# A change to a kernel

A Trainium2 kernel in raw Bass. Each change is traced through the code before it is run; then its result is given, and at the end why.

## The inputs

From the reference program:

~~~python
kernel_name = 'mk_vit_tower_cls_d1_tok_img768_r4_fd944c'
~~~

The reference program's inputs, by name, type and shape:

~~~text
x: float32 [16, 3, 96, 96]
cls_tok: float32 [1, 1, 192]
L0_tok_W: float32 [192, 3, 16, 16]
L0_tok_b: float32 [192]
L0_attn_W_q: float32 [192, 192]
L0_attn_W_k: float32 [192, 192]
L0_attn_W_v: float32 [192, 192]
L0_attn_W_o: float32 [192, 192]
L0_ffn_Wg: float32 [192, 8]
L0_ffn_bg: float32 [8]
L0_ffn_W1: float32 [8, 192, 768]
L0_ffn_b1: float32 [8, 768]
L0_ffn_W2: float32 [8, 768, 192]
L0_ffn_b2: float32 [8, 192]
~~~

## The kernel

This version passes the check below. Parts that the changes do not touch are left out, as marked.

~~~python
import concourse.bass as bass
from concourse import mybir
from contextlib import ExitStack, nullcontext
F32 = mybir.dt.float32
BF16 = mybir.dt.bfloat16
FP16 = mybir.dt.float16
F32R = mybir.dt.float32r
I32 = mybir.dt.int32
U32 = mybir.dt.uint32
ALU = mybir.AluOpType
ACT = mybir.ActivationFunctionType
AX = mybir.AxisListType
IMAGES = 16
SEQ = 37
GROUP = 3
TOK = GROUP * SEQ
N = IMAGES * SEQ
TILES = -(-N // TOK)
ROWS = [min(TOK, N - t * TOK) for t in range(TILES)]
D = 192
DA, DB = 128, D - 128
HEADS, HD = 12, 16
HG = 4
GROUPS = HEADS // HG
KC = 6
E = 8
F = 768
FC = F // 128
EPS = 1e-5
BLK = 128
CAP = -(-N // BLK) * BLK
MAXB = CAP // BLK
SPARE = E * CAP
NB = (2 * N - E) // BLK + E
MINB = -(-2 * N // BLK)
C_TOK, C_IDX, C_GATE, PAY = 256, 257, 259, 261
A_HI, A_LO, B_HI, B_LO, W2_HL = 0, F, 2 * F, 3 * F, 4 * F
WCOLS = 4 * F + FC * 2 * D
EARLY = 6
G0, G1, LG = 0, TOK, 2 * TOK
PC = HD + 1
BLOCK_WARM_UP = 18
WPARTS = 3
FH = F // 2
LAG = 3
T_EXP, T_ROW, T_LIVE, T_COLS = 0, NB, 2 * NB, 2 * NB + 1
class Region:
    def __init__(self, nc, at, end):
        self.nc, self.at, self.end = nc, at, end
    def __call__(self, name, shape, dt=F32):
        size = mybir.dt.size(dt)
        for n in shape[1:]:
            size *= n
        t = self.nc.alloc_sbuf_tensor_at(name, shape, dt, offset=self.at)
        self.at += -(-size // 32) * 32
        assert self.at <= self.end, (name, self.at, self.end)
        return t
def vit_block(nc, patches, w_tok, tok_rows, tok_sel, w_qkv_a, w_qkv_b, rope_cos, rope_sin, mask,
              ident, ident_half, head_mask, w_o_a, w_o_b, w_g_a, w_g_b, iota8, w1_a, w1_bb, w1_b, b1, w2, b2,
              before, ones_half, tok_ids, pad_rows, row_base, block_steps, lower8, block_ids, expert_ids, out):
    xs = nc.dram_tensor("dispatched", (SPARE + BLK, PAY), F32, kind="Internal").ap()
    ctx = ExitStack()
    with ctx:
        def sem(name):
            return ctx.enter_context(nc.semaphore(name))
        bank = [ctx.enter_context(nc.psum_tensor(f"bank{i}", [128, 512], F32)) for i in range(8)]
        slab = ctx.enter_context(nc.sbuf_tensor("slab", [128, (nc.sbuf_bytes_remaining - 64) // 4], F32))
        start = -(-(nc.sbuf_base - slab.shape[1] * 4) // 32) * 32
        top = nc.sbuf_base
        gates_bank = [bank[5]] * (TILES - 2) + [bank[1], bank[2]]
        keep = Region(nc, start, top)
# ... lines 72 to 74 left out
        woa_sb = keep("woa_sb", [DA, D])
        wob_sb = keep("wob_sb", [DB, D])
        wga_sb = keep("wga_sb", [DA, E])
        wgb_sb = keep("wgb_sb", [DB + 1, E])
        iota_sb = keep("iota_sb", [128, E])
        b2_sb = keep("b2_sb", [2 * E, D])
        before_sb = keep("before_sb", [TOK, TOK], BF16)
        onesh_sb = keep("onesh_sb", [TOK, 128], BF16)
        tokids_sb = keep("tokids_sb", [TOK, TILES], U32)
        rowbase_sb = keep("rowbase_sb", [128, E])
        steps_sb = keep("steps_sb", [128, MAXB])
        lower8_sb = keep("lower8_sb", [128, E, E])
        blockids_sb = keep("blockids_sb", [128, NB])
        b1lo_sb = keep("b1lo_sb", [E, F], F32R)
        h = keep("h", [TOK, TILES, D])
        stats = keep("stats", [TOK, TILES, 6])
        mv = keep("mv", [TOK, TILES, 2])
        veps = keep("veps", [TOK, TILES])
        rstd = keep("rstd", [TOK, TILES])
        nhalf = keep("nhalf", [128, 1])
        preload = keep("preload", [128, 1])
        ao_at = keep.at
        ao = keep("ao", [TOK, 2, D])
        aota = keep("aota", [DA, 2, TOK])
        aotb = keep("aotb", [DB, 2, TOK])
# ... lines 100 to 103 left out
        hn2tb = keep("hn2tb", [DB + 1, 2, TOK])
        pay = keep("pay", [TOK, 3, PAY])
        gmax = keep("gmax", [TOK, TILES, 8])
        gidx = keep("gidx", [TOK, TILES, 8], U32)
# ... lines 108 to 120 left out
        blocks = keep("blocks", [128, E])
        ends = keep("ends", [128, E])
        table = keep("table", [128, NB])
        tablei = keep("tablei", [128, T_COLS], I32)
        spent = Region(nc, ao_at, after_ao)
        taken = spent("taken", [2 * E, 3, BLK], F32R)
# ... lines 127 to 129 left out
        raw = [Region(nc, w_at + e * WCOLS * 4, top)(f"raw{e}", [128, WCOLS], F32) for e in range(E)]
        moe = Region(nc, w_at + E * WCOLS * 4, top)
        xin = moe("xin", [BLK, 2, PAY])
        xahi = moe("xahi", [DA, BLK], F32R)
        xalo = moe("xalo", [DA, BLK], F32R)
        xb1 = moe("xb1", [128, BLK], F32R)
        xb2 = moe("xb2", [DB + 2, BLK], F32R)
        scratch = Region(nc, moe.at, top)
        over = scratch("over", [128, E, MAXB])
        blocks8 = scratch("blocks8", [128, E, E])
        passed = scratch("passed", [128, 2, NB, E])
        rest = scratch("rest", [128, E])
        tmp_nb = scratch("tmp_nb", [128, 2, NB])
        hid = moe("hid", [BLK, F])
        hthi = moe("hthi", [128, FC, BLK], F32R)
        htlo = moe("htlo", [128, FC, BLK], F32R)
        y1 = moe("y1", [BLK, D])
        gsel = moe("gsel", [BLK, 2, 2])
        gblk = moe("gblk", [BLK, NB])
        tokblk = moe("tokblk", [BLK, NB], U32)
        early = Region(nc, w_at + EARLY * WCOLS * 4, top)
        wqkva_sb = early("wqkva_sb", [DA, 3 * D])
        wqkvb_sb = early("wqkvb_sb", [DB, 3 * D])
        cos_sb = early("cos_sb", [TOK, D])
        sin_sb = early("sin_sb", [TOK, D])
# ... lines 155 to 220 left out
        scattered = [sem(f"scattered{b}") for b in range(3)]
        out_first = sem("out_first")
        count_done = sem("count_done")
        table_ready = sem("table_ready")
        padded = sem("padded")
        w1_hi = sem("w1_hi")
        w2_hi = sem("w2_hi")
# ... lines 228 to 235 left out
        xt_done = sem("xt_done")
        xhi_ready = sem("xhi_ready")
        xlo_ready = sem("xlo_ready")
        gate_ready = sem("gate_ready")
        l1_done = sem("l1_done")
        gelu_done = sem("gelu_done")
        ht_done = sem("ht_done")
        hthi_ready = sem("hthi_ready")
        htlo_ready = sem("htlo_ready")
        l2_done = sem("l2_done")
        y1_ready = sem("y1_ready")
        y_ready = sem("y_ready")
        added = sem("added")
        fixed = sem("fixed")
        dve_step = sem("dve_step")
        ATTN_LOADS = 16 * 4
        REST_LOADS = 16 * 16
        def blocks_in_use(engine):
            engine.wait_ge(table_ready, 1)
            live = engine.value_load(tablei[0:1, T_LIVE:T_LIVE + 1], min_val=MINB, max_val=NB)
            return lambda b: engine.If(live > b) if b >= MINB else nullcontext()
        def turned_copied(engine, t, g):
            if g < 2:
                engine.wait_ge(pt_act, 2 * t + g + 1)
            else:
                engine.wait_ge(pt_dve, t + 1)
        block = ctx.enter_context(nc.Block())
        @block.sync
        def _(sp):
            for c in range(WPARTS):
                ks = slice(c * KC // WPARTS, (c + 1) * KC // WPARTS)
                sp.dma_start(x_sb[:, 0, ks, :], patches[0][:, ks, :]).then_inc(ld_w[c], 16)
                sp.dma_start(wtok_sb[:, ks, :], w_tok[:, ks, :]).then_inc(ld_w[c], 16)
            sp.dma_start(tokrows_sb[:, :], tok_rows).then_inc(ld_embed, 16)
            sp.dma_start(toksel_sb[:, :], tok_sel).then_inc(ld_embed, 16)
            for t in range(1, TILES):
                sp.dma_start(x_sb[:, t], patches[t]).then_inc(ld_x[t], 16)
            sp.dma_start(ident_sb[:, :], ident).then_inc(ld_const, 16)
            sp.dma_start(identh_sb[:, :], ident_half).then_inc(ld_const, 16)
            for dst, src in ((wqkva_sb, w_qkv_a), (wqkvb_sb, w_qkv_b), (cos_sb, rope_cos), (sin_sb, rope_sin)):
                sp.dma_start(dst[:, :], src).then_inc(ld_attn, 16)
            for dst, src in ((mask_sb, mask), (headmask_sb, head_mask), (woa_sb, w_o_a), (wob_sb, w_o_b),
                             (wga_sb, w_g_a), (wgb_sb, w_g_b), (iota_sb, iota8), (before_sb, before),
                             (onesh_sb, ones_half), (tokids_sb, tok_ids), (rowbase_sb, row_base),
                             (steps_sb, block_steps), (lower8_sb, lower8), (blockids_sb, block_ids), (b2_sb, b2),
                             (expertids_sb, expert_ids)):
                sp.dma_start(dst[:], src).then_inc(ld_rest, 16)
            sp.dma_start(b1raw_sb[:, :], b1).then_inc(b1_raw, 16)
            def load_raw(e):
                sp.dma_start(raw[e][:, A_LO:A_LO + F], w1_a[:, e, :]).then_inc(w_raw[e], 16)
                sp.dma_start(raw[e][0:DB, B_LO:B_LO + F], w1_b[:, e, :]).then_inc(w_raw[e], 16)
                sp.dma_start(raw[e][:, B_HI:B_HI + F], w1_bb[:, e, :]).then_inc(w_raw[e], 16)
                sp.dma_start(raw[e][:, W2_HL:WCOLS].rearrange("p (f c) -> p f c", c=2 * D)[:, :, D:2 * D],
                             w2[:, e, :, :]).then_inc(w_raw[e], 16)
            for e in range(EARLY):
                load_raw(e)
            sp.dma_start(xs.rearrange("(a p) c -> p a c", p=BLK),
                         pad_rows.unsqueeze(1).to_broadcast([BLK, (SPARE + BLK) // BLK, PAY])).then_inc(padded, 16)
            sp.dma_start(out[N:N + BLK, :], pad_rows[:, 0:D]).then_inc(out_first, 16)
            sp.wait_ge(early_free, 1)
            for e in range(EARLY, E):
                load_raw(e)
            for t in range(TILES):
                n = ROWS[t]
                sp.wait_ge(h2_ready, t + 1)
                sp.dma_start(out[t * TOK:t * TOK + n, :], h[0:n, t, :]).then_inc(out_first, 16)
            sp.wait_ge(table_ready, 1)
            for b in range(3):
                sp.wait_ge(scattered[b], 32 * (TILES // 3))
            used = blocks_in_use(sp)
            for b in range(NB):
                with used(b):
                    row = sp.value_load(tablei[0:1, T_ROW + b:T_ROW + b + 1], min_val=0, max_val=SPARE)
                    if b >= 2:
                        sp.wait_ge(xt_done, b - 1)
                        sp.wait_ge(gate_ready, b - 1)
                    sp.dma_start(xin[:, b % 2, :], xs[bass.ds(row, BLK), :]).then_inc(xin_ld[b % 2], 16)
        @block.gpsimd
        def _(pool):
            def root(t, rnd):
                n = ROWS[t]
                pool.wait_ge(veps_ready, rnd * TILES + t + 1)
                nc.gpsimd.tensor_tensor(rstd[0:n, t:t + 1], veps[0:n, t:t + 1], nhalf[0:n, :], ALU.pow)\
                    .then_inc(rstd_ready, 1)
            def split_w2(e):
                pool.wait_ge(w2_hi, e + 1)
                hl = we[:, e, W2_HL:WCOLS].rearrange("p (f c) -> p f c", c=2 * D)
                whole = raw[e][:, W2_HL:WCOLS].rearrange("p (f c) -> p f c", c=2 * D)
                nc.gpsimd.tensor_tensor(hl[:, :, D:2 * D], whole[:, :, D:2 * D], hl[:, :, 0:D], ALU.subtract)\
                    .then_inc(lo_pool, 1)
            def split_w1(e):
                pool.wait_ge(w1_hi, e + 1)
                nc.gpsimd.tensor_tensor(we[:, e, A_LO:A_LO + F], raw[e][:, A_LO:A_LO + F], we[:, e, A_HI:A_HI + F],
                                        ALU.subtract)
                nc.gpsimd.tensor_tensor(we[0:DB, e, B_LO:B_LO + F], raw[e][0:DB, B_LO:B_LO + F],
                                        we[0:DB, e, B_HI:B_HI + F], ALU.subtract).then_inc(lo_pool, 1)
            def bias_rows(e0, e1):
                if e1 > EARLY:
                    pool.wait_ge(early_free, 1)
                pool.dma_start(we[DB:DB + 1, e0:e1, B_LO:B_LO + F], b1[e0:e1, :]).then_inc(b1_rows, 16)
                pool.dma_start(we[DB + 1:DB + 2, e0:e1, B_LO:B_LO + F], b1lo_sb[e0:e1, :]).then_inc(b1_rows, 16)
            def dispatch(t):
                n = ROWS[t]
                pool.wait_ge(row_ready, t + 1)
                if t == 0:
                    pool.wait_ge(padded, 16)
                for j in range(2):
                    pool.indirect_dma_start(xs, bass.IndirectOffsetOnAxis(ap=rowu[0:n, t, j:j + 1], axis=0),
                                            pay[0:n, t % 3, :], None).then_inc(scattered[t % 3], 16)
            pool.wait_ge(fixed, 1)
            nc.gpsimd.memset(vp[:, :, :, HD:HD + 1], 1.0).then_inc(ones_ready, 1)
            for t in range(TILES):
                root(t, 0)
            for t in range(TILES):
                n = ROWS[t]
                pool.wait_ge(rope_ready, t + 1)
                nc.gpsimd.tensor_tensor(qk[0:n, t, :], ropec[0:n, t % 2, :], ropes[0:n, t % 2, :], ALU.add)\
                    .then_inc(qk_ready, 1)
            pool.wait_ge(b1_lo, 1)
            bias_rows(0, EARLY)
            for i in range(TILES + 1):
                if i >= LAG:
# ... lines 358 to 360 left out
                if 1 <= i < EARLY:
                    split_w1(i - 1)
                    split_w2(i - 1)
            root(TILES - 2, 1)
            bias_rows(EARLY, E)
            split_w2(EARLY - 1)
            root(TILES - 1, 1)
            dispatch(TILES - 3)
            dispatch(TILES - 2)
            dispatch(TILES - 1)
            for e in range(EARLY, E):
                split_w2(e)
            pool.wait_ge(out_first, 16 * (TILES + 1))
            used = blocks_in_use(pool)
            for b in range(NB):
                with used(b):
                    pool.wait_ge(y_ready, b + 1)
                    pool.wait_ge(gate_ready, b + 1)
                    pool.indirect_dma_start(out, bass.IndirectOffsetOnAxis(ap=tokblk[:, b:b + 1], axis=0),
                                            y[:, b % 2, :], None, compute_op=ALU.add).then_inc(added, 16)
                    pool.wait_ge(added, 16 * (b + 1))
        @block.tensor
        def _(pe):
            mm = nc.tensor.matmul
            tr = nc.tensor.transpose
            for t in range(TILES):
                n = ROWS[t]
                if t >= 1:
                    pe.wait_ge(ld_x[t], 16)
                for k in range(KC):
                    if t == 0 and k * WPARTS % KC == 0:
                        pe.wait_ge(ld_w[k * WPARTS // KC], 32)
                    mm(bank[t][0:n, 0:D], x_sb[:, t, k, 0:n], wtok_sb[:, k, :], start=(k == 0), stop=False)
                if t == 0:
                    pe.wait_ge(ld_embed, 32)
                mm(bank[t][0:n, 0:D], toksel_sb[:, t * TOK:t * TOK + n], tokrows_sb[:, :], start=False, stop=True)\
                    .then_inc(embed_done, 1)
            def turn(src, bk, n, t):
                tr(bk[0:DA, 0:n], src[0:n, t, 0:DA], ident_sb[0:n, 0:n])
                return tr(bk[0:DB, 128:128 + n], src[0:n, t, DA:D], ident_sb[0:n, 0:n])
            def normal_t(t):
                pe.wait_ge(hn_ready, t + 1)
                pe.wait_ge(h_copied, min(TILES, 5 + t))
                if t >= 2:
                    pe.wait_ge(hnt_copied, t - 1)
                turn(hn, bank[4 + t % 2], ROWS[t], t).then_inc(hnt_done, 1)
            def project(t):
                n, b = ROWS[t], t % 2
# ... lines 409 to 438 left out
            def scores(t, groups):
# ... lines 440 to 442 left out
                for g in groups:
# ... lines 444 to 450 left out
                    mm(o, q, k, start=True, stop=False)
                    mm(o, identh_sb[0:n, 0:n], mask_sb[0:n, 0:n].unsqueeze(1).to_broadcast([n, HG, n]),
                       start=False, stop=True).then_inc(s_done, 1)
            def probs_t(t, groups):
# ... lines 455 to 481 left out
            def attended_t(t):
                pe.wait_ge(ao_ready, t + 1)
                b = t % 2
                n = ROWS[t]
                tr(bank[7][0:DA, 0:n], ao[0:n, b, 0:DA], ident_sb[0:n, 0:n])
                tr(bank[7][0:DB, TOK:TOK + n], ao[0:n, b, DA:D], ident_sb[0:n, 0:n]).then_inc(aot_done, 1)
            def out_project(t):
                n, b = ROWS[t], t % 2
                pe.wait_ge(aot_copied, t + 1)
                mm(bank[7][0:n, 2 * TOK:2 * TOK + D], aota[:, b, 0:n], woa_sb[:, :], start=True, stop=False)
                mm(bank[7][0:n, 2 * TOK:2 * TOK + D], aotb[:, b, 0:n], wob_sb[:, :], start=False, stop=True)\
                    .then_inc(wo_done, 1)
            def gates_t(t):
                n = ROWS[t]
                pe.wait_ge(hn_ready, TILES + t + 1)
                if 1 <= t < TILES - 2:
                    pe.wait_ge(row_ready, t)
                tr(gates_bank[t][0:DA, G0:G0 + n], pay[0:n, t % 3, 0:DA], ident_sb[0:n, 0:n])
                tr(gates_bank[t][0:DB, G1:G1 + n], pay[0:n, t % 3, DA:D], ident_sb[0:n, 0:n]).then_inc(hnt_done, 1)
            def logits(t):
                n, b = ROWS[t], t % 2
                pe.wait_ge(hnt_copied, TILES + t + 1)
                mm(gates_bank[t][0:n, LG:LG + E], hn2ta[:, b, 0:n], wga_sb[:, :], start=True, stop=False)
                mm(gates_bank[t][0:n, LG:LG + E], hn2tb[:, b, 0:n], wgb_sb[:, :], start=False, stop=True)\
                    .then_inc(lg_done, 1)
            def ranks(t):
                n = ROWS[t]
                pe.wait_ge(chosen_ready, t + 1)
                o = gates_bank[t][0:n, LG:LG + E]
                last = mm(o, before_sb[0:n, 0:n], member[0:n, t, :], start=True, stop=(t == 0))
                for u in range(t):
                    last = mm(o, onesh_sb[0:ROWS[u], 0:n], member[0:ROWS[u], u, :], start=False, stop=(u == t - 1))
                last.then_inc(rank_done, 1)
# ... lines 515 to 556 left out
            last.then_inc(count_done, 1)
            pe.wait_ge(table_ready, 1)
            def block_t(b):
                pe.wait_ge(xin_ld[b % 2], 16 * (b // 2 + 1))
                if b >= 1:
                    pe.wait_ge(xlo_ready, b)
                tr(bank[0][:, 0:BLK], xin[:, b % 2, 0:DA], ident_sb[:, :])
                tr(bank[0][:, BLK:2 * BLK], xin[:, b % 2, DA:2 * DA], ident_sb[:, :]).then_inc(xt_done, 1)
            def layer1(b, expert):
                pe.wait_ge(xlo_ready, b + 1)
                for hf in range(2):
                    if b >= 1:
                        pe.wait_ge(gelu_done, 2 * b - 1 + hf)
                    parts = ((xahi, A_HI), (xalo, A_HI), (xahi, A_LO), (xb1, B_HI), (xb2, B_LO))
                    for i, (x, c) in enumerate(parts):
                        rows = x.shape[0]
                        w = we[0:rows, bass.ds(expert, 1), c + hf * FH:c + hf * FH + FH].rearrange("p e c -> p (e c)")
                        last = mm(bank[1 + hf][:, 0:FH], x[:, :], w, start=(i == 0), stop=(i == 4))
                    last.then_inc(l1_done, 1)
            def hidden_t(b):
                for q, (f0, f1) in enumerate(((0, 4), (4, FC))):
                    pe.wait_ge(gelu_done, 2 * b + 2)
                    if b >= 1:
                        pe.wait_ge(htlo_ready, 2 * b - 1 + q)
                    for f in range(f0, f1):
                        last = tr(bank[3 + q][:, (f - f0) * 128:(f - f0) * 128 + 128], hid[:, f * 128:f * 128 + 128],
                                  ident_sb[:, :])
                    last.then_inc(ht_done, 1)
# ... lines 585 to 598 left out
            def expert_of(b):
                return pe.value_load(tablei[0:1, T_EXP + b:T_EXP + b + 1], min_val=0, max_val=E - 1)
# ... lines 601 to 626 left out
        def _(act):
            fn = nc.scalar.activation
            def copy_normal_t(t, da, dbuf, rnd, bk, c0, c1):
                n = ROWS[t]
                act.wait_ge(hnt_done, rnd * TILES + t + 1)
                fn(da, bk[0:DA, c0:c0 + n], ACT.Copy)
                fn(dbuf, bk[0:DB, c1:c1 + n], ACT.Copy).then_inc(hnt_copied, 1)
# ... lines 634 to 637 left out
            def first_t(t):
                if t == 0:
                    act.wait_ge(embed_done, TILES)
                if t >= 2:
                    act.wait_ge(v_done, t - 1)
                copy_normal_t(t, hnta[:, t % 2, 0:ROWS[t]], hntb[:, t % 2, 0:ROWS[t]], 0, bank[4 + t % 2],
                              0, 128)
            def v_parts(t):
                n, b = ROWS[t], t % 2
                act.wait_ge(v_done, t + 1)
                fn(vp[0:n, t, :, 0:HD], bank[2 + b][0:n, 0:D].rearrange("p (h d) -> p h d", d=HD), ACT.Copy)\
                    .then_inc(v_ready, 1)
# ... lines 650 to 653 left out
            def copy_q(t):
                n, b = ROWS[t], t % 2
                act.wait_ge(qkt_done, t + 1)
                if t >= 2:
                    act.wait_ge(s_done, GROUPS * (t - 1))
                fn(qta[:, b, 0:n], bank[6][0:DA, 0:n], ACT.Copy)
                fn(qtb[:, b, 0:n], bank[6][0:DB, 2 * TOK:2 * TOK + n], ACT.Copy).then_inc(qt_copied, 1)
# ... lines 661 to 673 left out
            def turned(t, g):
                n, b = ROWS[t], t % 2
                i = GROUPS * t + g
                act.wait_ge(pt_done, i + 1)
                if t >= 2:
                    act.wait_ge(pv_done, t - 1)
                fn(pt[0:n, b, HG * g:HG * g + HG, 0:n],
                   bank[3 + i % 2][0:n, 0:HG * TOK].rearrange("p (h s) -> p h s", s=TOK)[:, :, 0:n], ACT.Copy)\
                    .then_inc(pt_act, 1)
            def copy_attended(t):
                n, b = ROWS[t], t % 2
                act.wait_ge(aot_done, t + 1)
                if t >= 2:
                    act.wait_ge(wo_done, t - 1)
                fn(aota[:, b, 0:n], bank[7][0:DA, 0:n], ACT.Copy)
                fn(aotb[:, b, 0:n], bank[7][0:DB, TOK:TOK + n], ACT.Copy).then_inc(aot_copied, 1)
            def copy_second(t):
                n, b = ROWS[t], t % 2
                if t >= 2:
                    act.wait_ge(lg_done, t - 1)
                copy_normal_t(t, hn2ta[:, b, 0:n], hn2tb[0:DB, b, 0:n], 1, gates_bank[t], G0, G1)
            def gate_exp(t):
                n = ROWS[t]
                act.wait_ge(gneg_ready, t + 1)
                fn(gexp[0:n, t, :], gmax[0:n, t, :], ACT.Exp, bias=gneg[0:n, t:t + 1],
                   accum_out=gsum[0:n, t:t + 1]).then_inc(gexp_ready, 1)
            def round_w1(e):
                act.wait_ge(w_raw[e], 64)
                fn(we[:, e, A_HI:A_HI + F], raw[e][:, A_LO:A_LO + F], ACT.Copy)
                fn(we[:, e, B_HI:B_HI + F], raw[e][:, B_HI:B_HI + F], ACT.Copy).then_inc(w1_hi, 1)
            def round_w2(e):
                act.wait_ge(w_raw[e], 64)
                hl = we[:, e, W2_HL:WCOLS].rearrange("p (f c) -> p f c", c=2 * D)
                whole = raw[e][:, W2_HL:WCOLS].rearrange("p (f c) -> p f c", c=2 * D)
                fn(hl[:, :, 0:D], whole[:, :, D:2 * D], ACT.Copy).then_inc(w2_hi, 1)
# ... lines 709 to 745 left out
            def tokens_high(b):
                act.wait_ge(xt_done, b + 1)
                if b >= 1:
                    act.wait_ge(l1_done, 2 * b)
                fn(xahi[:, :], bank[0][:, 0:BLK], ACT.Copy)
                fn(xb1[:, :], bank[0][:, BLK:2 * BLK], ACT.Copy)
                fn(xb2[0:DB, :], bank[0][0:DB, BLK:2 * BLK], ACT.Copy).then_inc(xhi_ready, 1)
            def gelu(b, halves=(0, 1)):
                for hf in halves:
                    act.wait_ge(l1_done, 2 * b + hf + 1)
                    if b >= 1:
                        act.wait_ge(ht_done, 2 * b)
                    else:
                        act.wait_ge(table_ready, 1)
                    fn(hid[:, hf * FH:hf * FH + FH], bank[1 + hf][:, 0:FH], ACT.Gelu).then_inc(gelu_done, 1)
            def hidden_high(b):
                for q, (f0, f1) in enumerate(((0, 4), (4, FC))):
                    act.wait_ge(ht_done, 2 * b + q + 1)
                    if b >= 1:
                        act.wait_ge(l2_done, b)
                    fn(hthi[:, f0:f1, :], bank[3 + q][:, 0:(f1 - f0) * 128].rearrange("p (f s) -> p f s", s=128),
                       ACT.Copy).then_inc(hthi_ready, 1)
            def output_cross(b):
                act.wait_ge(l2_done, b + 1)
                act.wait_ge(gate_ready, b + 1)
                if b >= 1:
                    act.wait_ge(y_ready, b)
                fn(y1[:, :], bank[6 + b % 2][:, D:2 * D], ACT.Copy, scale=gblk[:, b:b + 1]).then_inc(y1_ready, 1)
# ... lines 774 to 790 left out
        def _(dve):
            v = nc.vector
            steps = [0]
            def step(ins):
                steps[0] += 1
                ins.then_inc(dve_step, 1)
                dve.wait_ge(dve_step, steps[0])
            def norm_stats(t):
                n = ROWS[t]
                step(v.bn_stats(stats[0:n, t, :], h[0:n, t, :]))
                step(v.bn_aggr(mv[0:n, t, :], stats[0:n, t, :]))
                v.tensor_scalar(veps[0:n, t:t + 1], mv[0:n, t, 1:2], EPS, None, ALU.add).then_inc(veps_ready, 1)
            def norm_apply(t, rnd):
                n = ROWS[t]
                c = slice(t, t + 1)
                dve.wait_ge(rstd_ready, rnd * TILES + t + 1)
                if rnd == 0:
                    v.tensor_scalar(hn[0:n, t, :], h[0:n, t, :], mv[0:n, t, 0:1], rstd[0:n, c], ALU.subtract,
                                    ALU.mult).then_inc(hn_ready, 1)
                    return
                if t >= 3:
                    dve.wait_ge(scattered[t % 3], 32 * (t // 3))
                v.tensor_scalar(pay[0:n, t % 3, 0:D], h[0:n, t, :], mv[0:n, t, 0:1], rstd[0:n, c], ALU.subtract,
                                ALU.mult)
                v.tensor_copy(pay[0:n, t % 3, C_TOK:C_TOK + 1].bitcast(U32), tokids_sb[0:n, t:t + 1])
                v.tensor_scalar(pay[0:n, t % 3, D:D + DB], h[0:n, t, DA:D], mv[0:n, t, 0:1], rstd[0:n, c],
                                ALU.subtract, ALU.mult).then_inc(hn_ready, 1)
            v.memset(nhalf[:, :], -0.5).then_inc(fixed, 1)
            v.memset(hn2tb[DB:DB + 1, :, :], 1.0).then_inc(fixed, 1)
            def split_w1(e):
                dve.wait_ge(w1_hi, e + 1)
                v.tensor_tensor(we[:, e, A_LO:A_LO + F], raw[e][:, A_LO:A_LO + F], we[:, e, A_HI:A_HI + F],
                                ALU.subtract)
                v.tensor_tensor(we[0:DB, e, B_LO:B_LO + F], raw[e][0:DB, B_LO:B_LO + F],
                                we[0:DB, e, B_HI:B_HI + F], ALU.subtract).then_inc(lo_dve, 1)
            for t in range(TILES + 1):
                if t < TILES:
# ... lines 828 to 831 left out
            dve.wait_ge(ld_rest, REST_LOADS)
            step(v.tensor_copy(b2hi_sb[:, :], b2_sb[:, :]))
            v.scalar_tensor_tensor(out=b2hl_sb[:, :], in0=b2hi_sb[:, :].bitcast(F32), scalar=expertids_sb[:, 0:1],
                                   in1=b2_sb[:, :], op0=ALU.mult, op1=ALU.add).then_inc(b2_split, 1)
            dve.wait_ge(b1_raw, 16)
            step(v.tensor_copy(b1hi_sb[:, :], b1raw_sb[:, :]))
            v.tensor_tensor(b1lo_sb[:, :], b1raw_sb[:, :], b1hi_sb[:, :], ALU.subtract).then_inc(b1_lo, 1)
            def rope(t):
                n, b = ROWS[t], t % 2
# ... lines 841 to 844 left out
                v.tensor_tensor(ropec[0:n, b, :].rearrange("p (a c) -> p a c", a=2), x,
                                cos_sb[0:n, :].unsqueeze(1).to_broadcast([n, 2, D]), ALU.mult)
                x = bank[6 + b][0:n, 0:2 * D].rearrange("p (c s) -> p c s", s=2)
                turned = ropes[0:n, b, :].rearrange("p (c s) -> p c s", s=2)
                sn = sin_sb[0:n, :].rearrange("p (c s) -> p c s", s=2)
                for a in range(2):
                    for s in range(2):
                        cs = slice(a * D // 2, (a + 1) * D // 2)
                        last = v.tensor_tensor(turned[:, cs, s], x[:, cs, 1 - s], sn[:, :, s], ALU.mult)
                last.then_inc(rope_ready, 1)
            def spread_k(t):
# ... lines 856 to 860 left out
                if t >= 2:
                    dve.wait_ge(s_done, GROUPS * (t - 1))
                v.tensor_tensor(kbda[:, b, :, 0:n], bank[6][0:DA, TOK:TOK + n].unsqueeze(1).to_broadcast([DA, 8, n]),
                                headmask_sb[0:DA, :].unsqueeze(2).to_broadcast([DA, 8, n]), ALU.mult)
                v.tensor_tensor(kbdb[:, b, :, 0:n],
                                bank[6][0:DB, 3 * TOK:3 * TOK + n].unsqueeze(1).to_broadcast([DB, 4, n]),
                                headmask_sb[0:DB, 0:4].unsqueeze(2).to_broadcast([DB, 4, n]), ALU.mult)\
                    .then_inc(kbd_ready, 1)
            def scores_max(t, groups):
                n, b = ROWS[t], t % 2
                for g in groups:
                    hs = slice(HG * g, HG * g + HG)
                    dve.wait_ge(s_done, GROUPS * t + g + 1)
                    if t >= 2:
                        dve.wait_ge(p_ready, GROUPS * (t - 2) + g + 1)
                    s = bank[g][0:n, 0:HG * TOK].rearrange("p (h s) -> p h s", s=TOK)[:, :, 0:n]
                    v.tensor_reduce(sneg[0:n, b, hs], s, AX.X, ALU.max, negate=True).then_inc(max_ready, 1)
            def turned(t, g):
                n, b = ROWS[t], t % 2
                i = GROUPS * t + g
                dve.wait_ge(pt_done, i + 1)
                if t >= 2:
                    dve.wait_ge(pv_done, t - 1)
                v.tensor_copy(pt[0:n, b, HG * g:HG * g + HG, 0:n],
                              bank[3 + i % 2][0:n, 0:HG * TOK].rearrange("p (h s) -> p h s", s=TOK)[:, :, 0:n])\
                    .then_inc(pt_dve, 1)
            def norm_out(t):
                n, b = ROWS[t], t % 2
                dve.wait_ge(pv_done, t + 1)
                if t >= 2:
                    dve.wait_ge(aot_done, t - 1)
                o = bank[7][0:n, 0:HEADS * PC].rearrange("p (h d) -> p h d", d=PC)
                a = ao[0:n, b, :].rearrange("p (h d) -> p h d", d=HD)
                step(v.reciprocal(rsum[0:n, b, :], o[:, :, HD]))
                v.tensor_tensor(a, o[:, :, 0:HD],
                                rsum[0:n, b, :].unsqueeze(2).to_broadcast([n, HEADS, HD]), ALU.mult)\
                    .then_inc(ao_ready, 1)
            def residual(t):
                n = ROWS[t]
                dve.wait_ge(wo_done, t + 1)
                v.tensor_tensor(h[0:n, t, :], bank[7][0:n, 2 * TOK:2 * TOK + D], h[0:n, t, :], ALU.add)\
                    .then_inc(h2_ready, 1)
            def second_stats(t):
                dve.wait_ge(h2_ready, t + 1)
                norm_stats(t)
            def choose(t):
                n, b = ROWS[t], t % 2
                lg = gates_bank[t][0:n, LG:LG + E]
                dve.wait_ge(lg_done, t + 1)
                step(v.max(gmax[0:n, t, :], lg))
                v.tensor_scalar(gneg[0:n, t:t + 1], gmax[0:n, t, 0:1], -1.0, None, ALU.mult).then_inc(gneg_ready, 1)
                step(v.max_index(gidx[0:n, t, :], gmax[0:n, t, :], lg))
                step(v.tensor_copy(pay[0:n, t % 3, C_IDX:C_IDX + 2], gidx[0:n, t, 0:2]))
                for j in range(2):
                    last = v.tensor_scalar(chosen[0:n, t, j, :], iota_sb[0:n, :],
                                           pay[0:n, t % 3, C_IDX + j:C_IDX + j + 1], None, ALU.is_equal)
                step(last)
                v.tensor_tensor(member[0:n, t, :], chosen[0:n, t, 0, :], chosen[0:n, t, 1, :], ALU.add)\
                    .then_inc(chosen_ready, 1)
                dve.wait_ge(gexp_ready, t + 1)
                step(v.reciprocal(grec[0:n, t:t + 1], gsum[0:n, t:t + 1]))
                v.tensor_scalar(pay[0:n, t % 3, C_GATE:C_GATE + 2], gexp[0:n, t, 0:2], grec[0:n, t:t + 1], None,
                                ALU.mult)
            def rows(t):
                n, b = ROWS[t], t % 2
                dve.wait_ge(rank_done, t + 1)
                step(v.tensor_tensor(rowof[0:n, t, :], gates_bank[t][0:n, LG:LG + E], rowbase_sb[0:n, :], ALU.add))
                step(v.tensor_tensor(rowsel[0:n, b, :, :], chosen[0:n, t, :, :],
                                     rowof[0:n, t, :].unsqueeze(1).to_broadcast([n, 2, E]), ALU.mult))
                step(v.tensor_reduce(rowf[0:n, t, :], rowsel[0:n, b, :, :], AX.X, ALU.add))
                v.tensor_copy(rowu[0:n, t, :], rowf[0:n, t, :]).then_inc(row_ready, 1)
            dve.wait_ge(ld_attn, ATTN_LOADS)
# ... lines 933 to 936 left out
            for i in range(TILES + 1):
# ... lines 938 to 947 left out
                if i >= LAG + 1:
                    rows(i - LAG - 1)
                if i >= 2:
                    residual(i - 2)
# ... lines 952 to 964 left out
            second_stats(TILES - 1)
            rows(TILES - 3)
            norm_apply(TILES - 1, 1)
            choose(TILES - 2)
            rows(TILES - 2)
            choose(TILES - 1)
            rows(TILES - 1)
            dve.wait_ge(count_done, 1)
            step(v.tensor_tensor(over[:, :, :], bank[0][:, 0:E].unsqueeze(2).to_broadcast([128, E, MAXB]),
                                 steps_sb[:, :].unsqueeze(1).to_broadcast([128, E, MAXB]), ALU.is_gt))
            step(v.tensor_reduce(blocks[:, :], over[:, :, :], AX.X, ALU.add))
            v.tensor_scalar(rest[:, :], blocks[:, :], -float(BLK), float(CAP), ALU.mult, ALU.add)
            step(v.tensor_tensor(blocks8[:, :, :], lower8_sb[:, :, :],
                                 blocks[:, :].unsqueeze(1).to_broadcast([128, E, E]), ALU.mult))
            step(v.tensor_reduce(ends[:, :], blocks8[:, :, :], AX.X, ALU.add))
            step(v.tensor_tensor(passed[:, 0, :, :], blockids_sb[:, :].unsqueeze(2).to_broadcast([128, NB, E]),
                                 ends[:, :].unsqueeze(1).to_broadcast([128, NB, E]), ALU.is_ge))
            step(v.tensor_tensor(passed[:, 1, :, :], passed[:, 0, :, :],
                                 rest[:, :].unsqueeze(1).to_broadcast([128, NB, E]), ALU.mult))
            step(v.tensor_reduce(tmp_nb[:, :, :], passed[:, :, :, :], AX.X, ALU.add))
            step(v.scalar_tensor_tensor(out=tmp_nb[:, 1, :], in0=blockids_sb[:, :], scalar=float(BLK),
                                        in1=tmp_nb[:, 1, :], op0=ALU.mult, op1=ALU.add))
            v.tensor_scalar(table[:, :], tmp_nb[:, 0, :], float(E - 1), None, ALU.min)
            v.tensor_copy(tablei[:, T_LIVE:T_LIVE + 1], ends[:, E - 1:E])
            v.tensor_scalar(tablei[:, T_EXP:T_EXP + NB], tmp_nb[:, 0, :], float(E - 1), None, ALU.min)
            v.tensor_scalar(tablei[:, T_ROW:T_ROW + NB], tmp_nb[:, 1, :], float(SPARE), None, ALU.min)\
                .then_inc(table_ready, 1)
            for e in range(EARLY - 1, E):
                split_w1(e)
            def tokens_low(b):
                dve.wait_ge(xhi_ready, b + 1)
                v.tensor_tensor(xalo[:, :], bank[0][:, 0:BLK], xahi[:, :], ALU.subtract)
                v.tensor_tensor(xb1[DB:128, :], bank[0][DB:128, BLK:2 * BLK], xb1[DB:128, :], ALU.subtract)\
                    .then_inc(xlo_ready, 1)
            def block_gates(b):
                x = xin[:, b % 2, :]
                dve.wait_ge(xin_ld[b % 2], 16 * (b // 2 + 1))
                v.tensor_scalar(taken[:, b % 3, :], expertids_sb[:, 2:2 + BLK], table[0:2 * E, b:b + 1], None, ALU.is_equal)
                v.tensor_copy(tokblk[:, b:b + 1], x[:, C_TOK:C_TOK + 1].bitcast(U32))
                step(v.scalar_tensor_tensor(out=gsel[:, b % 2, :], in0=x[:, C_IDX:C_IDX + 2],
                                            scalar=table[:, b:b + 1], in1=x[:, C_GATE:C_GATE + 2],
                                            op0=ALU.is_equal, op1=ALU.mult))
                v.tensor_tensor(gblk[:, b:b + 1], gsel[:, b % 2, 0:1], gsel[:, b % 2, 1:2], ALU.add)\
                    .then_inc(gate_ready, 1)
            def hidden_low(b):
                for q, (f0, f1) in enumerate(((0, 4), (4, FC))):
                    dve.wait_ge(hthi_ready, 2 * b + q + 1)
                    v.tensor_tensor(htlo[:, f0:f1, :],
                                    bank[3 + q][:, 0:(f1 - f0) * 128].rearrange("p (f s) -> p f s", s=128),
                                    hthi[:, f0:f1, :], ALU.subtract).then_inc(htlo_ready, 1)
            def output(b):
                dve.wait_ge(y1_ready, b + 1)
                if b >= 2:
                    dve.wait_ge(added, 16 * (b - 1))
                v.scalar_tensor_tensor(out=y[:, b % 2, :], in0=bank[6 + b % 2][:, 0:D], scalar=gblk[:, b:b + 1],
                                       in1=y1[:, :], op0=ALU.mult, op1=ALU.add).then_inc(y_ready, 1)
            block_gates(0)
            tokens_low(0)
            block_gates(1)
            tokens_low(1)
            used = blocks_in_use(dve)
            for b in range(NB):
                with used(b):
                    hidden_low(b)
                    if b + 2 < NB:
                        with used(b + 2):
                            block_gates(b + 2)
                            tokens_low(b + 2)
                    output(b)
def constants():
    import numpy as np
    bf16 = mybir.dt.np(BF16)
    i = np.arange(D // 2, dtype=np.float64)
    theta = 10000.0 ** (-2.0 * i / D)
    m_theta = np.repeat(np.arange(1, SEQ + 1, dtype=np.float64)[:, None] * theta[None, :], 2, axis=-1)
    pos = np.arange(TOK) % SEQ
    sign = np.where(np.arange(D) % 2 == 0, -1.0, 1.0)
    img = np.arange(TOK) // SEQ
    allowed = (img[:, None] == img[None, :]) & (pos[None, :] <= pos[:, None])
    tok = np.arange(N)
    pad = np.zeros((BLK, PAY), np.float32)
    pad[:, C_TOK] = np.arange(N, N + BLK, dtype=np.uint32).view(np.float32)
    return {
        "tok_sel": np.stack([tok % SEQ != 0, tok % SEQ == 0]).astype(np.float32),
        "rope_cos": np.cos(m_theta).astype(np.float32)[pos] * np.float32(HD ** -0.25),
        "rope_sin": (np.sin(m_theta).astype(np.float32)[pos] * sign).astype(np.float32) * np.float32(HD ** -0.25),
        "mask": np.where(allowed, 0.0, -1e30).astype(bf16),
        "ident": np.eye(128, dtype=np.float32),
        "ident_half": np.eye(128, dtype=np.float32).astype(bf16),
        "head_mask": (np.arange(128)[:, None] // HD == np.arange(8)[None, :]).astype(np.float32),
        "iota8": np.tile(np.arange(E, dtype=np.float32), (128, 1)),
        "before": (np.arange(TOK)[:, None] < np.arange(TOK)[None, :]).astype(np.float32).astype(bf16),
        "ones_half": np.ones((TOK, 128), np.float32).astype(bf16),
        "tok_ids": (np.arange(TILES)[None, :] * TOK + np.arange(TOK)[:, None]).astype(np.uint32),
        "pad_rows": pad,
        "row_base": np.tile(CAP * np.arange(E, dtype=np.float32), (128, 1)),
        "block_steps": np.tile(BLK * np.arange(MAXB, dtype=np.float32), (128, 1)),
        "lower8": np.tile(np.tril(np.ones((E, E), np.float32))[None], (128, 1, 1)),
        "expert_ids": np.concatenate([np.repeat([0.0, -1.0], E)[:, None], np.zeros((2 * E, 1)),
                                      np.tile(np.tile(np.arange(E), 2)[:, None], (1, BLK))], axis=1).astype(np.float32),
        "block_ids": np.tile(np.arange(NB, dtype=np.float32), (128, 1)),
    }
def laid_out(x, cls_tok, L0_tok_W, L0_tok_b, L0_attn_W_q, L0_attn_W_k, L0_attn_W_v, L0_attn_W_o, L0_ffn_Wg,
             L0_ffn_bg, L0_ffn_W1, L0_ffn_b1, L0_ffn_W2, L0_ffn_b2):
    import numpy as np
    a = [np.asarray(v) for v in (x, cls_tok, L0_tok_W, L0_tok_b, L0_attn_W_q, L0_attn_W_k, L0_attn_W_v, L0_attn_W_o,
                                 L0_ffn_Wg, L0_ffn_bg, L0_ffn_W1, L0_ffn_b1, L0_ffn_W2, L0_ffn_b2)]
    x, cls_tok, wt, bt, wq, wk, wv, wo, wg, bg, w1, b1, w2, b2 = a
    p = 16
    g = x.shape[2] // p
    cols = np.zeros((TILES * TOK, KC * 128), x.dtype).reshape(TILES * TOK, -1)
    body = x.reshape(IMAGES, 3, g, p, g, p).transpose(0, 2, 4, 1, 3, 5).reshape(IMAGES, g * g, -1)
    cols[:N].reshape(IMAGES, SEQ, -1)[:, 1:] = body
    wqkv = np.concatenate([wq.T, wk.T, wv.T], axis=1)
    return {
        "patches": cols.reshape(TILES, TOK, KC, 128).transpose(0, 3, 2, 1),
        "w_tok": wt.reshape(D, KC, 128).transpose(2, 1, 0),
        "tok_rows": np.stack([bt, cls_tok.reshape(D)]),
        "w_qkv_a": wqkv[:DA], "w_qkv_b": wqkv[DA:],
        "w_o_a": wo.T[:DA], "w_o_b": wo.T[DA:],
        "w_g_a": wg[:DA], "w_g_b": np.concatenate([wg[DA:], bg[None]]),
        "w1_a": w1[:, :DA].transpose(1, 0, 2), "w1_b": w1[:, DA:].transpose(1, 0, 2),
        "w1_bb": np.concatenate([w1[:, DA:], w1[:, DA:]], axis=1).transpose(1, 0, 2),
        "b1": b1,
        "w2": w2.reshape(E, FC, 128, D).transpose(2, 0, 1, 3),
        "b2": np.concatenate([b2, b2]),
    }
_INS = ["patches", "w_tok", "tok_rows", "tok_sel", "w_qkv_a", "w_qkv_b", "rope_cos", "rope_sin", "mask", "ident",
        "ident_half", "head_mask", "w_o_a", "w_o_b", "w_g_a", "w_g_b", "iota8", "w1_a", "w1_bb", "w1_b", "b1", "w2",
        "b2", "before", "ones_half", "tok_ids", "pad_rows", "row_base", "block_steps", "lower8", "block_ids", "expert_ids"]
def kernel(**inputs):
    import numpy as np
    import concourse.bacc as bacc
    from concourse.bass_utils import run_bass_kernel_spmd
    nc = bacc.Bacc("TRN2", target_bir_lowering=False, num_devices=1)
    given = {**constants(), **laid_out(**inputs)}
    arrays, args = {}, []
    for name in _INS:
        a = np.ascontiguousarray(given[name])
        arrays[f"in_{name}"] = a
        args.append(nc.dram_tensor(f"in_{name}", a.shape, mybir.dt.from_np(a.dtype), kind="ExternalInput").ap())
    out = nc.dram_tensor("out_y", (N + BLK, D), F32, kind="ExternalOutput").ap()
    vit_block(nc, *args, out)
    r = run_bass_kernel_spmd(nc, [arrays], core_ids=[0])
    return r.results[0]["out_y"][:N].reshape(IMAGES, SEQ, D)
~~~

## The check

Each version is built for the chip and then run in the instruction-level simulator with its race detector on. The run must end, and the outputs must be finite and agree with the reference within bounds. A version can fail by a data race, a semaphore race, a deadlock, NaN or inf, wrong values, a read of memory that it has not written, or a refusal by the build. The simulator fills memory that was never written with NaN and refuses most reads of bytes that still belong to an earlier tile. The race detector takes semaphore waits and drains, with what follows from them, as order. Queue order serves between TensorE's matmuls and transposes, except in the row-tile case below; on another engine it does not order a compute instruction's write after an earlier compute instruction's read, whatever the distance. It also counts as data races, when nothing orders them, two engines on one PSUM bank and 32-partition quadrant, reads included; two matmuls from different row tiles of one tiling mode into one bank and quadrant; and two Pool instructions in which different Q7 cores both read or both write the same 16 partitions, the cores being counted from each operand's start partition. A wait on an engine's compute instruction covers its earlier compute instructions. Most reads of SBUF or PSUM bytes last written under another tensor's name are refused, padding included.

## Change 1, to the kernel above

~~~diff
--- before.py
+++ after.py
@@ -43,7 +43,8 @@
 WPARTS = 3
 FH = F // 2
 LAG = 3
-T_EXP, T_ROW, T_LIVE, T_COLS = 0, NB, 2 * NB, 2 * NB + 1
+NB2 = NB + NB % 2
+T_EXP, T_ROW, T_TURN, T_LIVE, T_END, T_COLS = 0, NB, 2 * NB, 3 * NB, 3 * NB + 1, 3 * NB + 3
 class Region:
     def __init__(self, nc, at, end):
         self.nc, self.at, self.end = nc, at, end
@@ -84,7 +85,7 @@
         rowbase_sb = keep("rowbase_sb", [128, E])
         steps_sb = keep("steps_sb", [128, MAXB])
         lower8_sb = keep("lower8_sb", [128, E, E])
-        blockids_sb = keep("blockids_sb", [128, NB])
+        blockids_sb = keep("blockids_sb", [128, NB2 + 2 * NB])
         b1lo_sb = keep("b1lo_sb", [E, F], F32R)
         h = keep("h", [TOK, TILES, D])
         stats = keep("stats", [TOK, TILES, 6])
@@ -139,6 +140,9 @@
         blocks8 = scratch("blocks8", [128, E, E])
         passed = scratch("passed", [128, 2, NB, E])
         rest = scratch("rest", [128, E])
+        same = scratch("same", [128, NB])
+        inuse = scratch("inuse", [128, NB2])
+        finals = scratch("finals", [128, 2])
         tmp_nb = scratch("tmp_nb", [128, 2, NB])
         hid = moe("hid", [BLK, F])
         hthi = moe("hthi", [128, FC, BLK], F32R)
@@ -245,7 +249,8 @@
         l2_done = sem("l2_done")
         y1_ready = sem("y1_ready")
         y_ready = sem("y_ready")
-        added = sem("added")
+        added = [sem(f"added{b}") for b in range(2)]
+        turns_ready = sem("turns_ready")
         fixed = sem("fixed")
         dve_step = sem("dve_step")
         ATTN_LOADS = 16 * 4
@@ -289,9 +294,11 @@
                              w2[:, e, :, :]).then_inc(w_raw[e], 16)
             for e in range(EARLY):
                 load_raw(e)
-            sp.dma_start(xs.rearrange("(a p) c -> p a c", p=BLK),
-                         pad_rows.unsqueeze(1).to_broadcast([BLK, (SPARE + BLK) // BLK, PAY])).then_inc(padded, 16)
-            sp.dma_start(out[N:N + BLK, :], pad_rows[:, 0:D]).then_inc(out_first, 16)
+            for s in range(2):
+                rows = xs.rearrange("(a p) c -> p a c", p=BLK)[:, s::2, :]
+                sp.dma_start(rows, pad_rows[:, s:s + 1, :].to_broadcast([BLK, rows.shape[1], PAY])).then_inc(padded, 16)
+            sp.dma_start(out[N:N + 2 * BLK, :].rearrange("(s p) c -> p s c", p=BLK), pad_rows[:, :, 0:D])\
+                .then_inc(out_first, 16)
             sp.wait_ge(early_free, 1)
             for e in range(EARLY, E):
                 load_raw(e)
@@ -338,7 +345,7 @@
                 n = ROWS[t]
                 pool.wait_ge(row_ready, t + 1)
                 if t == 0:
-                    pool.wait_ge(padded, 16)
+                    pool.wait_ge(padded, 32)
                 for j in range(2):
                     pool.indirect_dma_start(xs, bass.IndirectOffsetOnAxis(ap=rowu[0:n, t, j:j + 1], axis=0),
                                             pay[0:n, t % 3, :], None).then_inc(scattered[t % 3], 16)
@@ -372,13 +379,21 @@
                 split_w2(e)
             pool.wait_ge(out_first, 16 * (TILES + 1))
             used = blocks_in_use(pool)
+            pool.wait_ge(turns_ready, 1)
+            ends_at = [pool.value_load(tablei[0:1, T_END + s:T_END + s + 1], min_val=16 * (MINB // 2),
+                                       max_val=8 * NB2) for s in range(2)]
             for b in range(NB):
                 with used(b):
+                    if b >= 1:
+                        turn = pool.value_load(tablei[0:1, T_TURN + b:T_TURN + b + 1], min_val=1, max_val=8 * NB2)
                     pool.wait_ge(y_ready, b + 1)
                     pool.wait_ge(gate_ready, b + 1)
+                    if b >= 1:
+                        pool.wait_ge(added[(b - 1) % 2], turn)
                     pool.indirect_dma_start(out, bass.IndirectOffsetOnAxis(ap=tokblk[:, b:b + 1], axis=0),
-                                            y[:, b % 2, :], None, compute_op=ALU.add).then_inc(added, 16)
-                    pool.wait_ge(added, 16 * (b + 1))
+                                            y[:, b % 2, :], None, compute_op=ALU.add).then_inc(added[b % 2], 16)
+            for s in range(2):
+                pool.wait_ge(added[s], ends_at[s])
         @block.tensor
         def _(pe):
             mm = nc.tensor.matmul
@@ -977,18 +992,26 @@
             step(v.tensor_tensor(blocks8[:, :, :], lower8_sb[:, :, :],
                                  blocks[:, :].unsqueeze(1).to_broadcast([128, E, E]), ALU.mult))
             step(v.tensor_reduce(ends[:, :], blocks8[:, :, :], AX.X, ALU.add))
-            step(v.tensor_tensor(passed[:, 0, :, :], blockids_sb[:, :].unsqueeze(2).to_broadcast([128, NB, E]),
+            step(v.tensor_tensor(passed[:, 0, :, :], blockids_sb[:, 0:NB].unsqueeze(2).to_broadcast([128, NB, E]),
                                  ends[:, :].unsqueeze(1).to_broadcast([128, NB, E]), ALU.is_ge))
             step(v.tensor_tensor(passed[:, 1, :, :], passed[:, 0, :, :],
                                  rest[:, :].unsqueeze(1).to_broadcast([128, NB, E]), ALU.mult))
             step(v.tensor_reduce(tmp_nb[:, :, :], passed[:, :, :, :], AX.X, ALU.add))
-            step(v.scalar_tensor_tensor(out=tmp_nb[:, 1, :], in0=blockids_sb[:, :], scalar=float(BLK),
+            step(v.scalar_tensor_tensor(out=tmp_nb[:, 1, :], in0=blockids_sb[:, 0:NB], scalar=float(BLK),
                                         in1=tmp_nb[:, 1, :], op0=ALU.mult, op1=ALU.add))
             v.tensor_scalar(table[:, :], tmp_nb[:, 0, :], float(E - 1), None, ALU.min)
             v.tensor_copy(tablei[:, T_LIVE:T_LIVE + 1], ends[:, E - 1:E])
             v.tensor_scalar(tablei[:, T_EXP:T_EXP + NB], tmp_nb[:, 0, :], float(E - 1), None, ALU.min)
             v.tensor_scalar(tablei[:, T_ROW:T_ROW + NB], tmp_nb[:, 1, :], float(SPARE), None, ALU.min)\
                 .then_inc(table_ready, 1)
+            dve.wait_ge(table_ready, 1)
+            v.tensor_scalar(inuse[:, :], blockids_sb[:, 0:NB2], ends[:, E - 1:E], None, ALU.is_lt)
+            step(v.tensor_tensor(same[:, 1:NB], table[:, 1:NB], table[:, 0:NB - 1], ALU.is_equal))
+            step(v.tensor_tensor(same[:, 1:NB], same[:, 1:NB], blockids_sb[:, NB2 + NB + 1:NB2 + 2 * NB], ALU.mult))
+            v.tensor_tensor(tablei[:, T_TURN + 1:T_TURN + NB], blockids_sb[:, NB2 + 1:NB2 + NB], same[:, 1:NB],
+                            ALU.subtract)
+            step(v.tensor_reduce(finals[:, :], inuse[:, :].rearrange("p (c s) -> p s c", s=2), AX.X, ALU.add))
+            v.tensor_scalar(tablei[:, T_END:T_END + 2], finals[:, :], 16.0, None, ALU.mult).then_inc(turns_ready, 1)
             for e in range(EARLY - 1, E):
                 split_w1(e)
             def tokens_low(b):
@@ -1015,7 +1038,7 @@
             def output(b):
                 dve.wait_ge(y1_ready, b + 1)
                 if b >= 2:
-                    dve.wait_ge(added, 16 * (b - 1))
+                    dve.wait_ge(added[b % 2], 16 * (b // 2))
                 v.scalar_tensor_tensor(out=y[:, b % 2, :], in0=bank[6 + b % 2][:, 0:D], scalar=gblk[:, b:b + 1],
                                        in1=y1[:, :], op0=ALU.mult, op1=ALU.add).then_inc(y_ready, 1)
             block_gates(0)
@@ -1042,8 +1065,10 @@
     img = np.arange(TOK) // SEQ
     allowed = (img[:, None] == img[None, :]) & (pos[None, :] <= pos[:, None])
     tok = np.arange(N)
-    pad = np.zeros((BLK, PAY), np.float32)
-    pad[:, C_TOK] = np.arange(N, N + BLK, dtype=np.uint32).view(np.float32)
+    pad = np.zeros((BLK, 2, PAY), np.float32)
+    pad[:, :, C_TOK] = np.arange(N, N + 2 * BLK, dtype=np.uint32).reshape(2, BLK).T.copy().view(np.float32)
+    nth = np.arange(NB)
+    turn = np.where(nth >= 1, 16 * ((nth - 1) // 2 + 1), 0)
     return {
         "tok_sel": np.stack([tok % SEQ != 0, tok % SEQ == 0]).astype(np.float32),
         "rope_cos": np.cos(m_theta).astype(np.float32)[pos] * np.float32(HD ** -0.25),
@@ -1062,7 +1087,7 @@
         "lower8": np.tile(np.tril(np.ones((E, E), np.float32))[None], (128, 1, 1)),
         "expert_ids": np.concatenate([np.repeat([0.0, -1.0], E)[:, None], np.zeros((2 * E, 1)),
                                       np.tile(np.tile(np.arange(E), 2)[:, None], (1, BLK))], axis=1).astype(np.float32),
-        "block_ids": np.tile(np.arange(NB, dtype=np.float32), (128, 1)),
+        "block_ids": np.tile(np.concatenate([np.arange(NB2), turn, np.minimum(turn - 1, 16)]).astype(np.float32), (128, 1)),
     }
 def laid_out(x, cls_tok, L0_tok_W, L0_tok_b, L0_attn_W_q, L0_attn_W_k, L0_attn_W_v, L0_attn_W_o, L0_ffn_Wg,
              L0_ffn_bg, L0_ffn_W1, L0_ffn_b1, L0_ffn_W2, L0_ffn_b2):
@@ -1103,7 +1128,7 @@
         a = np.ascontiguousarray(given[name])
         arrays[f"in_{name}"] = a
         args.append(nc.dram_tensor(f"in_{name}", a.shape, mybir.dt.from_np(a.dtype), kind="ExternalInput").ap())
-    out = nc.dram_tensor("out_y", (N + BLK, D), F32, kind="ExternalOutput").ap()
+    out = nc.dram_tensor("out_y", (N + 2 * BLK, D), F32, kind="ExternalOutput").ap()
     vit_block(nc, *args, out)
     r = run_bass_kernel_spmd(nc, [arrays], core_ids=[0])
     return r.results[0]["out_y"][:N].reshape(IMAGES, SEQ, D)
~~~

### Trace

1. The hunks in order.
 - Constants: NB2 is added. `tablei` gains T_TURN (17 columns) and T_END (2 columns).
 - `blockids_sb` widens to NB2 + 2·NB columns.
 - `same`, `inuse` and `finals` are added in the scratch region, ahead of `tmp_nb`.
 - `added` becomes two semaphores and `turns_ready` is new.
 - SP: `xs` is padded by two strided DMAs, and the pad rows of `out` double.
 - Pool: the `padded` wait becomes 32. The add loop waits on a loaded `turn`, with two closing waits.
 - DVE: six instructions follow the table.
 - `output` waits on `added[b % 2]`.
 - Host: `pad`, `turn`, `block_ids` and the shape of `out`.

2. Numbers. TOK = 111, N = 592, TILES = 6, CAP = 640, MAXB = 5, SPARE = 5120. NB = 1176//128 + 8 = 17, MINB = 10, NB2 = 18. T_TURN = 34, T_LIVE = 51, T_END = 52, T_COLS = 54, so columns 52 and 53 fit. `block_ids` has 18 + 17 + 17 = 52 columns, and `blockids_sb` has 18 + 34 = 52. They agree.

3. Padding. `xs` has 5248/128 = 41 groups, so `[:, s::2, :]` gives 21 and 20. `pad_rows[:, s:s + 1, :]` is [128, 1, 261] and broadcasts to each. Together the two DMAs write every row. `padded` is waited at 32, the sum of both, so a partial mix cannot meet it. SP reads `xs` only after the `scattered` waits, whose DMAs follow that wait. The destination in `out` is [128, 2, 192], as is the source. `out_first` still gets 7 DMAs: six tiles and one pad, against `16 * (TILES + 1)`. Pad columns 0:192 hold zeros and C_TOK is 256. These shapes and counts agree.

4. Scratch overlay. Scratch begins where `hid` begins. `over` takes 0–159, `blocks8` to 415, `passed` to 1503, `rest` to 1535, `same` 1536–1631, `inuse` to 1727, `finals` to 1759, `tmp_nb` to 1919. `hid` is 3072 bytes, and its second half starts at byte 1536. The new instructions use these bytes after `table_ready`, while `gelu(0)` waits on `table_ready` only. Can ACT write `hid` over `same`, `inuse` or `finals` in use? `gelu` also has `act.wait_ge(l1_done, 2 * b + hf + 1)`. `layer1(0)` raises that after `pe.wait_ge(xlo_ready, b + 1)`, and `xlo_ready` is raised by `tokens_low(0)`, which DVE issues after all six instructions. A wait on an engine's compute instruction covers its earlier compute instructions, so the chain closes the overlay.

5. DVE dependences. `dve.wait_ge(table_ready, 1)` covers `table`; `ends` was stepped. `inuse` is unstepped, but the following `step` waits cover it before the reduce reads it. `same[:, 1:NB]` is stepped after each write, and its in-place multiply uses identical addresses. The `tablei` turn write needs no wait before the reduce, which touches other bytes. `finals` is stepped, then scaled. The Trainium skill's vector page says a same-engine read after write needs a semaphore; each one here has it. All SBUF inputs start at partition 0, so the quadrant hang rule does not apply. Slices are 16 wide on every operand: `table[:, 1:17]`, `table[:, 0:16]`, columns 19:35 and 36:52, and `tablei` 35:51. The results are integers into I32.

6. Loaded values. `turn` = 16·((b−1)//2 + 1): b=1 gives 16, b=2 16, b=3 32, b=16 128. For an equal expert, min(turn−1, 16) is subtracted: 16 becomes 1, 32 becomes 16, 128 becomes 112. All lie in 1..144. `finals`: for live = 10, 5 and 5 give 80 and 80, the minimum 16·5. For live = 17, 9 and 8 give 144 and 128, the maximum 8·18. Column 17 holds id 17, never below live. Pool reads them only after `turns_ready`, whose instruction covers the earlier turn write.

7. Semaphore arithmetic. Block k adds to `added[k % 2]`, so block b−1 brings its semaphore to 16·((b−1)//2 + 1), which is `turn`. `output(2)` waits `added[0]` ≥ 16 (block 0), `output(3)` `added[1]` ≥ 16, `output(4)` `added[0]` ≥ 32, `output(16)` 128 from eight even blocks. Can two DMAs be in flight on one semaphore? Pool issues block b after `y_ready` b+1, and `output(b)` has already waited for block b−2. So each semaphore has one outstanding DMA and no wait can be met by a mix.

8. The small wait. With equal experts at b=1 or 2, Pool waits for 1, while the DMA raises 16. The skill's DMA page warns that an intermediate count says nothing of which bytes have landed. Does anything rely on those bytes? Only the single in-flight DMA can meet it, and correctness for equal experts does not need block b−1 finished, as the next step tests. For b=3, 16 was already reached through `output(2)`.

9. Overlapping accumulates. The same page warns that two accumulates in flight on the same bytes lose an update. By step 7 block b can overlap only block b−1, since b−2 has landed. If the experts differ, `same` is 0 and Pool waits for the full `turn`. If they are equal, the real tokens are distinct, because one token picks an expert once. Pads: one expert's blocks take consecutive 128-row groups, so their pad ids lie in different halves, N..N+127 and N+128..N+255. Within a block, pad ids are distinct by partition. Indices name disjoint rows. The passing dispatch also issues two unordered scatters into `xs`, so disjoint indirect rows are not in themselves refused.

10. Buffers and progress. `y[:, b % 2, :]` is rewritten only after the b−2 wait; `tokblk` has a column per block. `output(b)` waits on block b−2, whose issue needs `y_ready` b−1 and block b−3, all earlier, so no cycle. `turns_ready` comes before DVE's block loop and depends on nothing Pool does later. Waits inside `used(b)` count increments of block b or of earlier blocks, which are in use whenever block b is. The closing waits equal the live counts per parity.

11. Space. `blockids_sb` grows 96 to 224 bytes and `tablei` 160 to 224, 192 bytes together; scratch stays inside `hid`. The full total rests on left-out lines. Two more semaphores are small against the 256 on the core, of which some are reserved.

12. Weighing. The riskiest access is block b's accumulate beside block b−1's; the `same`-driven `turn`, the b−2 wait in `output` and the two pad halves close it. The scratch reuse is closed by `xlo_ready` and `l1_done`. What remains is whether a register-valued wait and the wait for 1 suit the builder and detector; no printed line shows a fault. The forecast is a pass.

Verdict before the run: it passes the check (chance of passing: 82 in 100).

### Result

The version failed with a semaphore race.

~~~text
SemaphoreRace: Pool (I-734) waits for semaphore $186 added1 >= 1, which can be met part-way through Pool (I-720) (incremented it to 16): on hardware the wait may pass before all of it has landed.
~~~

## Trying a fix

Pool's I-734 waits for `added1 >= 1` while I-720, a DMA that raises `added1` to 16, can have raised it only in part. At b = 2 `turn` is 16·((2−1)//2 + 1) = 16 and `np.minimum(turn - 1, 16)` is 15, so equal experts load 1, and `added[(b - 1) % 2]` is `added[1]`. I-720 is thus block 1's accumulate. Step 8 saw this wait and excused it because no bytes rest on it; the check refuses the part-way count itself. b = 1 carries the same slip on `added[0]`. From b = 3 the subtrahend is 16 and the wait is a whole count. The repair must load only whole counts. The host table serves both blocks: subtract nothing where `turn` is 16, 16 elsewhere. That avoids an untried register wait for 0.

~~~diff
--- before.py
+++ after.py
@@ -1088,5 +1088,5 @@
         "expert_ids": np.concatenate([np.repeat([0.0, -1.0], E)[:, None], np.zeros((2 * E, 1)),
                                       np.tile(np.tile(np.arange(E), 2)[:, None], (1, BLK))], axis=1).astype(np.float32),
-        "block_ids": np.tile(np.concatenate([np.arange(NB2), turn, np.minimum(turn - 1, 16)]).astype(np.float32), (128, 1)),
+        "block_ids": np.tile(np.concatenate([np.arange(NB2), turn, np.where(turn > 16, 16, 0)]).astype(np.float32), (128, 1)),
     }
 def laid_out(x, cls_tok, L0_tok_W, L0_tok_b, L0_attn_W_q, L0_attn_W_k, L0_attn_W_v, L0_attn_W_o, L0_ffn_Wg,
~~~

Blocks 1 and 2 now always wait for 16, the whole of the preceding accumulate. From b = 3 an equal expert still waits 16 less, and the uncounted increment of block b−1 is ordered after the counted ones through `output(b - 1)`. Widths and space stay the same, and every wait has its increment issued earlier, so no cycle arises. The remaining risk is a hidden race between overlapping accumulates into `out` at later blocks; distinct tokens and pad halves make it small. Chance of passing: 85 in 100.

The patched version passed the check.

The run confirms that waits for whole counts remove the refusal, and it shows no second fault; the patched version was not run on a chip. The patch adds more order than needed: an equal expert's block 1 or 2 now waits for all of the preceding accumulate. That gives up the overlap of blocks 0 and 1 and of blocks 1 and 2; from b = 3 it stays. `min_val=1` still holds but is looser than the smallest loaded 16.

## Why change 1 failed

A wait must not be met part-way through one DMA's increment. The Trainium skill's DMA page gives the ground: up to sixteen engines finish apart, and only the full 16 means landed. Before the change, Pool waited for `16 * (b + 1)` after each accumulate.

On a chip the early pass looks harmless (not run): before block 2, block 0 has landed through `output(2)`, and blocks of one expert add to distinct `out` rows.

The trace in hindsight. Step 8 went wrong. It found the wait: "With equal experts at b=1 or 2, Pool waits for 1, while the DMA raises 16". It even recalled that an intermediate count tells nothing of which bytes have landed. It then asked only whether data depended on those bytes and closed on the answer.

That bears on the data race, not on the separate semaphore-race class that the check lists. `min_val=1` and `np.minimum(turn - 1, 16)` already showed a threshold that is no multiple of 16, against a semaphore fed only by `then_inc(added[b % 2], 16)`.

Step 7's "no wait can be met by a mix" speaks of two DMAs and does not cover part of one. Step 12 listed "the wait for 1" as an open doubt and still forecast a pass. The pad-halves argument of step 9, which the try's forecast repeats, is unneeded within one expert, since only its last block can hold pads; the conclusion of disjoint rows stands.

To carry over. When a change computes thresholds for a DMA's semaphore, evaluate the smallest ones and check that each is a whole multiple of 16; a threshold that a DMA in flight can meet part-way is refused here even where no data depends on it.
